# A change to a kernel

A Trainium2 kernel in Tile for eight cores. Each change is traced through the code before it is run; then its result is given, and at the end why.

## The inputs

From the reference program:

~~~python
kernel_name = 'mk_seq_preln_d1_jaxref_r8_a8774b'
~~~

The reference program's inputs, by name, type and shape, before any split over the cores:

~~~text
L0_attn_x: bfloat16 [16, 512, 128]
L0_attn_delta: bfloat16 [128, 16, 1]
L0_attn_alpha: bfloat16 [128, 16, 1]
L0_attn_beta: bfloat16 [128, 16, 1]
L0_attn_gamma: bfloat16 [128, 16]
L0_attn_omega: bfloat16 [128]
L0_ffn_wqkv: bfloat16 [2, 128, 1536]
L0_ffn_q_scale: bfloat16 [2, 64]
L0_ffn_k_scale: bfloat16 [2, 64]
L0_ffn_wo: bfloat16 [2, 512, 128]
L0_ffn_ln_g: bfloat16 [2, 128]
L0_ffn_ln_b: bfloat16 [2, 128]
L0_ffn_w1: bfloat16 [2, 128, 682]
L0_ffn_b1: bfloat16 [2, 682]
L0_ffn_w2: bfloat16 [2, 341, 128]
L0_ffn_b2: bfloat16 [2, 128]
~~~

## The kernel

This version passes the check below.

~~~python
import numpy as np
import ml_dtypes
import concourse.bass as bass
from concourse import mybir
F = mybir.dt.float32
B = mybir.dt.bfloat16
ACT = mybir.ActivationFunctionType
ALU = mybir.AluOpType
AX = mybir.AxisListType
NEG = -1.0e30
def input_shard_spec():
    return {"L0_attn_x": (("core_a", "core_b", "hbm"), None, None)}
def _consts():
    p = np.arange(128)
    c = {}
    eye = np.eye(128, dtype=np.float32)
    c["ident"] = eye
    c["mdl"] = (p[:, None] % 16 == np.arange(16)[None, :]).astype(np.float32)
    c["cmat"] = eye - 1.0 / 128
    c["oned"] = np.full((128, 128), 1.0 / 128, np.float32)
    R = np.zeros((128, 128), np.float32)
    for h in range(2):
        for d in range(32):
            R[h * 64 + d, h * 64 + d + 32] = -1.0
            R[h * 64 + d + 32, h * 64 + d] = 1.0
    c["rott"] = R.T.copy()
    ssel = np.zeros((128, 4, 32), np.float32)
    for k in range(4):
        ssel[:64, k, 2 * k] = 1
        ssel[64:, k, 2 * k + 1] = 1
    c["ssel"] = ssel.reshape(128, -1)
    q = np.arange(64)
    key = np.arange(128)
    m = np.where((key[None, :] - 64 > q[:, None]) | (key[None, :] < q[:, None]), NEG, 0.0)
    m0 = np.where(key[None, :] < 64, NEG, m)
    c["masks"] = np.concatenate([m, m], 0)
    c["masks0"] = np.concatenate([m0, m], 0)
    mtv = np.zeros((128, 10, 128), np.float32)
    for v in range(10):
        w, pr = (v // 2, v % 2) if v < 8 else (0, v - 8)
        mtv[:64, v] = m if v < 8 else m0
        mtv[64 + 8 * w + 4 * pr:64 + 8 * w + 4 * pr + 4, v] = 1
    c["mtv"] = mtv.reshape(128, -1)
    rr0 = np.zeros((128, 8, 64), np.float32)
    rr0[:64] = np.eye(64)[:, None, :]
    rr0 = rr0.reshape(128, 4, 128)
    for r in range(32):
        rr0[64 + r, r % 4] = 1
    c["rr0"] = rr0.reshape(128, -1)
    half = np.arange(0, 64, 2, dtype=np.float64)
    inv = 1.0 / 10000.0 ** (half / 64)
    t = np.arange(1024, dtype=np.float64)[:512]
    fr = inv[:, None] * t[None, :]
    base = (half + 0.4 * 64) / (1.4 * 64)
    sc = base[:, None] ** ((t[None, :] - 256) / 32.0)
    rep = lambda a: np.concatenate([a] * 4, 0)
    tabs = [np.cos(fr) * sc * 8, np.sin(fr) * sc * 8, np.cos(fr) / sc, np.sin(fr) / sc]
    c["tabs"] = np.stack([rep(a) for a in tabs], 1).reshape(128, -1)
    small = {}
    small["ident32"] = eye
    small["msel"] = (p[:, None] // 16 == np.arange(8)[None, :]).astype(np.float32)
    ar = np.arange(8)
    small["mjt"] = (ar[None, :, None] - (p // 16)[:, None, None] == ar[None, None, :]).astype(np.float32).reshape(128, 64)
    small["tau"] = np.tile(ar, (128, 1)).astype(np.float32)
    small["jp1"] = np.tile(np.arange(1, 9), (128, 1)).astype(np.float32)
    small["j7"] = (7 - p // 16)[:, None].astype(np.float32)
    small["l20"] = np.full((128, 1), 20 * np.log(2.0), np.float32)
    small["eps"] = np.full((128, 1), 1e-5, np.float32)
    return c, small
def _pack(d, dtype):
    off, parts, o = {}, [], 0
    for k, v in d.items():
        off[k] = (o, v.shape[1])
        parts.append(v)
        o += v.shape[1]
    return off, np.concatenate(parts, 1).astype(dtype)
def kernel(tc, ins, outs):
    nc = tc.nc
    V, A, G, T = nc.vector, nc.scalar, nc.gpsimd, nc.tensor
    with (
        tc.sbuf_pool(name="const", bufs=1) as cp,
        tc.psum_pool(name="ps", bufs=1) as pp,
        nc.allow_low_precision(reason="bf16 activations"),
    ):
        _body(tc, nc, V, A, G, T, cp, pp, ins, outs)
def _body(tc, nc, V, A, G, T, cp, pp, ins, outs):
    emx = tc.sbuf_pool(name="ema", bufs=1)
    wk = emx.__enter__()
    cb, cs = _consts()
    boff = {}
    bparts = []
    for ci, keys in enumerate((("ident", "mdl"), ("rott", "ssel", "tabs"), ("rr0", "masks", "masks0", "mtv", "cmat", "oned"))):
        off, dat = _pack({k: cb[k] for k in keys}, ml_dtypes.bfloat16)
        boff.update({k: (ci,) + v for k, v in off.items()})
        bparts.append(dat)
    soff, sdat = _pack(cs, np.float32)
    sdram = nc.inline_tensor(sdat, name="cf32")
    def one(dt=F, n=512):
        return pp.tile([128, n], dt, tag="one", bufs=3, name="one")
    def sb():
        return pp.tile([128, 512], F, tag="sb", bufs=4, name="sb")
    E = mybir.EngineType
    msx = tc.manual_schedule(engines={E.Activation})
    msx.__enter__()
    xt = wk.tile([128, 8, 128], B, name="xt")
    nc.sync.dma_start(out=xt[:], in_=ins["L0_attn_x"][:, :, :].rearrange("b (c j) d -> (b c) j d", j=8))
    par = cp.tile([128, 65], B, name="par")
    for i, nm in enumerate(["delta", "alpha", "beta"]):
        nc.scalar.dma_start(out=par[:, 16 * i:16 * i + 16], in_=ins["L0_attn_" + nm][:, :, :].rearrange("d n o -> d (n o)"))
    nc.scalar.dma_start(out=par[:, 48:64], in_=ins["L0_attn_gamma"][:, :])
    nc.scalar.dma_start(out=par[:, 64:65], in_=ins["L0_attn_omega"][:].unsqueeze(1))
    A.preload_act_table_set("natural_log_exp_and_others")
    sm = cp.tile([128, sdat.shape[1]], F, name="sm")
    nc.sync.dma_start(out=sm[:], in_=sdram[:, :])
    cbt = []
    for i, dat in enumerate(bparts):
        cbt.append(cp.tile([128, dat.shape[1]], B, name=f"cbt{i}"))
    def load_cb(i):
        nc.sync.dma_start(out=cbt[i][:], in_=nc.inline_tensor(bparts[i], name=f"cbf{i}")[:, :])
    load_cb(0)
    wqkv = [cp.tile([128, 1536], B, name=f"wqkv{l}") for l in range(2)]
    wo = [cp.tile([128, 4, 128], B, name=f"wo{l}") for l in range(2)]
    w1 = [cp.tile([128, 682], B, name=f"w1{l}") for l in range(2)]
    w2 = [cp.tile([128, 3, 128], B, name=f"w2{l}") for l in range(2)]
    def load_w(l):
        nc.sync.dma_start(out=wo[l][:], in_=ins["L0_ffn_wo"][l, :, :].rearrange("(k p) d -> p k d", p=128))
        nc.sync.dma_start(out=w1[l][:], in_=ins["L0_ffn_w1"][l, :, :])
        nc.sync.dma_start(out=w2[l][:, 0:2, :], in_=ins["L0_ffn_w2"][l, 0:256, :].rearrange("(k p) d -> p k d", p=128))
        nc.sync.dma_start(out=w2[l][0:85, 2, :], in_=ins["L0_ffn_w2"][l, 256:341, :])
    load_cb(1)
    nc.sync.dma_start(out=wqkv[0][:], in_=ins["L0_ffn_wqkv"][0, :, :])
    rows = cp.tile([22, 128], B, name="rows")
    G.memset(rows[:], 0.0)
    nc.sync.dma_start(out=rows[0:2, :].rearrange("l (h d) -> l h d", h=2), in_=ins["L0_ffn_q_scale"][:, :].unsqueeze(1).broadcast_to([2, 2, 64]))
    nc.sync.dma_start(out=rows[2:4, :].rearrange("l (h d) -> l h d", h=2), in_=ins["L0_ffn_k_scale"][:, :].unsqueeze(1).broadcast_to([2, 2, 64]))
    nc.sync.dma_start(out=rows[4:6, :], in_=ins["L0_ffn_ln_g"][:, :])
    nc.sync.dma_start(out=rows[6:8, :], in_=ins["L0_ffn_ln_b"][:, :])
    nc.sync.dma_start(out=rows[8:10, :], in_=ins["L0_ffn_b2"][:, :])
    b1v = ins["L0_ffn_b1"][:, :].rearrange("l (a c) -> (l a) c", a=2)
    for q in range(4):
        nc.sync.dma_start(out=rows[10 + 3 * q:12 + 3 * q, :], in_=b1v[q, 0:256].rearrange("(k p) -> k p", k=2))
    for q in range(4):
        nc.sync.dma_start(out=rows[12 + 3 * q:13 + 3 * q, 0:85], in_=b1v[q:q + 1, 256:341])
    load_cb(2)
    load_w(0)
    nc.sync.dma_start(out=wqkv[1][:], in_=ins["L0_ffn_wqkv"][1, :, :])
    load_w(1)
    def CB(k):
        i, o, n = boff[k]
        return cbt[i][:, o:o + n]
    def CS(k):
        o, n = soff[k]
        return sm[:, o:o + n]
    ident = CB("ident")
    mdl = CB("mdl")
    def ln_tok(src, dst, tag, act_js):
        st = wk.tile([128, 8, 6], F, name="st" + tag)
        mv = wk.tile([128, 8, 2], F, name="mv" + tag)
        rs = wk.tile([128, 8], F, name="rs" + tag)
        for j in range(8):
            V.bn_stats(st[:, j, :], src[:, j, :])
        for j in range(8):
            V.bn_aggr(mv[:, j, :], st[:, j, :])
        A.activation(rs[:], mv[:, :, 1], ACT.Ln, bias=CS("eps"))
        A.activation(rs[:], rs[:], ACT.Exp, scale=-0.5)
        nb = wk.tile([128, 8], F, name="nb" + tag)
        V.scalar_tensor_tensor(nb[:], mv[:, :, 0], -1.0, rs[:], op0=ALU.mult, op1=ALU.mult)
        for j in range(8):
            v = src[:, j, :].rearrange("p (g d) -> p g d", g=8)
            if j in act_js:
                A.activation(dst(j), v, ACT.Identity, scale=rs[:, j:j + 1], bias=nb[:, j:j + 1])
            else:
                V.tensor_scalar(dst(j), v, mv[:, j, 0:1], rs[:, j:j + 1], op0=ALU.subtract, op1=ALU.mult)
    xnj = wk.tile([128, 8, 8, 16], B, name="xnj")
    ln_tok(xt, lambda j: xnj[:, :, j, :], "a", (1, 4, 7))
    ups = one(B, 1024)
    for g in range(8):
        T.transpose(ups[:, 128 * g:128 * g + 128], xnj[:, g, :, :].rearrange("p j d -> p (j d)"), ident)
    sg = wk.tile([128, 32], F, name="sg")
    V.tensor_scalar_max(sg[:], par[:, 0:32], -87.0)
    A.activation(sg[:], sg[:], ACT.Exp, scale=-1.0)
    V.tensor_scalar(sg[:], sg[:], 1.0, None, op0=ALU.add)
    V.reciprocal(sg[:], sg[:])
    rh = wk.tile([128, 2, 16], F, name="rh")
    qt = wk.tile([128, 16], F, name="qt")
    V.tensor_tensor(qt[:], sg[:, 0:16], sg[:, 16:32], op=ALU.mult)
    V.tensor_scalar(qt[:], qt[:], -1.0, 1.0, op0=ALU.mult, op1=ALU.add)
    A.activation(rh[:, 0, :], qt[:], ACT.Ln)
    V.tensor_tensor(rh[:, 1, :], par[:, 32:48], par[:, 48:64], op=ALU.mult)
    V.scalar_tensor_tensor(rh[:, 1, :], rh[:, 1, :], 0.25, sg[:, 0:16], op0=ALU.mult, op1=ALU.mult)
    sel = wk.tile([128, 8, 8, 16], B, name="sel")
    G.tensor_copy(sel[:], ident.rearrange("p (g d) -> p g d", g=8).unsqueeze(2).broadcast_to([128, 8, 8, 16]))
    mexp = wk.tile([128, 16, 128], B, name="mexp")
    G.tensor_copy(mexp[:], mdl.unsqueeze(2).broadcast_to([128, 16, 128]))
    def spread(dst, src, n, nm):
        hi = wk.tile([128, n], B, name="hi" + nm)
        lo = wk.tile([128, n], B, name="lo" + nm)
        V.tensor_copy(hi[:], src)
        V.tensor_tensor(lo[:], src, hi[:], op=ALU.subtract)
        for g in range(8):
            w = sel[:, g, :, :].rearrange("p j d -> p (j d)")
            T.matmul(dst[:, g, :], w, hi[:], start=True, stop=False)
            T.matmul(dst[:, g, :], w, lo[:], start=False, stop=True)
    gpt = one()
    gp3 = gpt[:, 0:256].rearrange("p (g n) -> p g n", g=8)
    spread(gp3, rh[:].rearrange("p a n -> p (a n)"), 32, "a")
    e1 = wk.tile([128, 8, 8, 2], B, name="e1")
    A.activation(e1[:].rearrange("p e g h -> p g h e"), gp3[:, :, 0:16].rearrange("p g (h e) -> p g h e", h=2), ACT.Exp, scale=CS("j7"))
    U = wk.tile([128, 8, 128], B, name="U")
    A.activation(U[:].rearrange("p g c -> p (g c)"), ups[:], ACT.Copy)
    selt = wk.tile([128, 2, 16, 8], F, name="selt")
    lcs = wk.tile([128, 2, 16], F, name="lcs")
    for i in range(2):
        V.tensor_tensor(selt[:, i, :, :].rearrange("p (g h) e -> p g h e", h=2),
                        gp3[:, :, 16 * i:16 * i + 16].rearrange("p g (h e) -> p g h e", h=2),
                        CS("msel").unsqueeze(1).unsqueeze(1).broadcast_to([128, 8, 2, 8]), op=ALU.mult)
    V.reduce_sum(lcs[:].rearrange("p a b -> p (a b)"), selt[:].rearrange("p a b c -> p (a b) c"), axis=AX.X)
    q8 = wk.tile([128, 16], F, name="q8")
    A.activation(q8[:], lcs[:, 0, :], ACT.Exp, scale=8.0)
    D0 = wk.tile([128, 16, 2, 64], F, name="D0")
    for i in range(2):
        A.activation(D0[:, 8 * i:8 * i + 8, :, :].rearrange("p g b c -> p g (b c)"), q8[:, 8 * i:8 * i + 8].unsqueeze(2).broadcast_to([128, 8, 128]), ACT.Copy)
        G.memset(D0[:, 8 * i:8 * i + 8, :, 0:1], 0.0)
    W1 = wk.tile([128, 8, 16, 16], B, name="W1")
    V.tensor_tensor(W1[:], e1[:].rearrange("p e g h -> p e (g h)").unsqueeze(2).broadcast_to([128, 8, 16, 16]),
                    mexp[:, :, 0:16].unsqueeze(1).broadcast_to([128, 8, 16, 16]), op=ALU.mult)
    H = wk.tile([128, 2056], B, name="H")
    G.memset(H[:, 0:1], 0.0)
    sps = []
    for half in range(2):
        sp = [sb(), sb()]
        for i in range(8):
            gn = half * 8 + i
            T.matmul(sp[i // 4][:, (i % 4) * 128:(i % 4) * 128 + 128], W1[:, :, :, gn].rearrange("p e d -> p (e d)"), U[:, gn // 2, :], start=True, stop=True)
        sps.append(sp)
    kx = wk.tile([128, 8, 16], F, name="kx")
    G.tensor_tensor(kx[:], rh[:, 0, :].unsqueeze(1).broadcast_to([128, 8, 16]), CS("tau").unsqueeze(2).broadcast_to([128, 8, 16]), op=ALU.mult)
    A.activation(kx[:], kx[:], ACT.Exp)
    G.tensor_tensor(kx[:], kx[:], rh[:, 1, :].unsqueeze(1).broadcast_to([128, 8, 16]), op=ALU.mult)
    kl = wk.tile([128, 8], F, name="kl")
    V.reduce_sum(kl[:], kx[:], axis=AX.X)
    V.tensor_tensor(kl[:, 0:1], kl[:, 0:1], par[:, 64:65], op=ALU.add)
    e2 = wk.tile([128, 16, 8], F, name="e2")
    V.tensor_tensor(e2[:], lcs[:, 0, :].unsqueeze(2).broadcast_to([128, 16, 8]), CS("jp1").unsqueeze(1).broadcast_to([128, 16, 8]), op=ALU.mult)
    A.activation(e2[:], e2[:], ACT.Exp)
    e2b = wk.tile([128, 16, 8], B, name="e2b")
    V.tensor_tensor(e2b[:], e2[:], lcs[:, 1, :].unsqueeze(2).broadcast_to([128, 16, 8]), op=ALU.mult)
    k3p = one()
    k3v = k3p[:, 0:64].rearrange("p (g t) -> p g t", g=8)
    spread(k3v, kl[:], 8, "b")
    def scan(half):
        for q in range(2):
            o = half * 1024 + q * 512
            V.tensor_tensor_scan(H[:, 1 + o:1 + o + 512], D0[:].rearrange("p g b c -> p (g b c)")[:, o:o + 512],
                                 sps[half][q][:], 0.0, op0=ALU.mult, op1=ALU.add)
    scan(0)
    W2 = wk.tile([128, 16, 128], B, name="W2")
    k3m = wk.tile([128, 8, 8, 8], F, name="k3m")
    k3 = wk.tile([128, 64], B, name="k3")
    W3 = wk.tile([128, 16, 64], B, name="W3")
    V.tensor_tensor(k3m[:], k3v.unsqueeze(2).broadcast_to([128, 8, 8, 8]), CS("mjt").rearrange("p (j t) -> p j t", j=8).unsqueeze(1).broadcast_to([128, 8, 8, 8]), op=ALU.mult)
    V.reduce_sum(k3[:], k3m[:].rearrange("p g j t -> p (g j) t"), axis=AX.X)
    V.tensor_tensor(W3[:], k3[:].unsqueeze(1).broadcast_to([128, 16, 64]), mexp[:, :, 0:64], op=ALU.mult)
    V.tensor_tensor(W2[:], e2b[:].rearrange("p a j -> p (a j)").unsqueeze(1).broadcast_to([128, 16, 128]), mexp[:], op=ALU.mult)
    scan(1)
    G.memset(H[:, 0:1024].rearrange("p (a c) -> p a c", c=64)[:, :, 0:1], 0.0)
    G.memset(H[:, 1024:2048].rearrange("p (a c) -> p a c", c=64)[:, :, 0:1], 0.0)
    yp = [sb(), sb()]
    x1 = cp.tile([128, 8, 128], F, name="x1")
    for hf in range(2):
        for g in range(4 * hf, 4 * hf + 4):
            o = yp[g // 4][:, (g % 4) * 128:(g % 4) * 128 + 128]
            T.matmul(o, U[:, g, :], W3[:, :, 8 * g:8 * g + 8].rearrange("p d j -> p j d"), start=True, stop=False)
            for nh in range(2):
                gn = 2 * g + nh
                T.matmul(o, H[:, gn * 128:gn * 128 + 128], W2[:, :, 8 * gn:8 * gn + 8].rearrange("p d j -> p j d"), start=False, stop=nh == 1)
        V.tensor_tensor(x1[:].rearrange("p j (g d) -> p g j d", g=8)[:, 4 * hf:4 * hf + 4],
                        yp[hf][:].rearrange("p (g j d) -> p g j d", g=4, j=8),
                        xt[:].rearrange("p j (g d) -> p g j d", g=8)[:, 4 * hf:4 * hf + 4], op=ALU.add)
    tp_ = one(B, 1024)
    T.transpose(tp_[:, 0:22], rows[:], ident[0:22, 0:22])
    cf = cp.tile([128, 22], F, name="cf")
    V.tensor_copy(cf[:], tp_[:, 0:22])
    lbb = cp.tile([128, 2], B, name="lbb")
    V.tensor_copy(lbb[:], tp_[:, 6:8])
    tabs, w1f, w1c, b1f = [], [], [], []
    for l in range(2):
        tabs.append(cp.tile([128, 4, 512], B, name=f"tb{l}"))
        w1c.append(cp.tile([128, 682], B, name=f"w1c{l}"))
        w1f.append(cp.tile([128, 682], B, name=f"w1f{l}"))
        b1f.append(cp.tile([128, 6], F, name=f"b1f{l}"))
    def mktab(l):
        for i in range(4):
            V.tensor_scalar(tabs[l][:, i, :], CB("tabs")[:, 512 * i:512 * i + 512], cf[:, l + 2 * (i // 2):l + 2 * (i // 2) + 1], None, op0=ALU.mult)
    def mkw1(l):
        V.tensor_scalar(w1f[l][:], w1[l][:], cf[:, 4 + l:5 + l], None, op0=ALU.mult)
        for hf in range(2):
            wc = one()
            T.matmul(wc[:, 0:341], CB("cmat"), w1f[l][:, 341 * hf:341 * hf + 341], start=True, stop=True)
            V.tensor_copy(w1c[l][:, 341 * hf:341 * hf + 341], wc[:, 0:341])
        bp = one()
        for ag in range(2):
            for k in range(3):
                n = 128 if k < 2 else 85
                o = 341 * ag + 128 * k
                T.matmul(bp[0:n, 3 * ag + k:3 * ag + k + 1], w1[l][:, o:o + n], lbb[:, l:l + 1], start=True, stop=True)
        for (lo, hi, c0, c1) in [(0, 128, 0, 2), (0, 128, 3, 5), (0, 85, 2, 3), (0, 85, 5, 6)]:
            V.tensor_tensor(b1f[l][lo:hi, c0:c1], bp[lo:hi, c0:c1], cf[lo:hi, 10 + 6 * l + c0:10 + 6 * l + c1], op=ALU.add)
    mktab(0)
    x2 = wk.tile([128, 8, 128], B, name="x2")
    ln_tok(x1, lambda j: x2[:, j, :].rearrange("p (g d) -> p g d", g=8), "b", (1, 4, 7))
    xps = one(B, 1024)
    for j in range(8):
        T.transpose(xps[:, 128 * j:128 * j + 128], x2[:, j, :], ident)
    X = cp.tile([128, 1024], F, name="X")
    for b in range(2):
        A.activation(X[:, 512 * b:512 * b + 512].rearrange("p (c j) -> p j c", j=8), xps[:].rearrange("p (j c) -> p j c", j=8)[:, :, 64 * b:64 * b + 64], ACT.Copy)
    emx.__exit__(None, None, None)
    wkx = tc.sbuf_pool(name="work", bufs=1, reuse_waits="tile")
    wk = wkx.__enter__()
    Rr, VA, VB, KF = [], [], [], []
    for b in range(2):
        t = cp.tile([96, 512], B, name=f"Rr{b}")
        G.tensor_copy(t[0:64, :], CB("rr0")[0:64, :])
        Rr.append(t)
        va = cp.tile([128, 4, 8, 65], B, name=f"VA{b}")
        vb = cp.tile([128, 4, 8, 65], B, name=f"VB{b}")
        kf = cp.tile([128, 4, 576], B, name=f"KF{b}")
        G.memset(va[:, :, :, 64:65], 1.0)
        G.memset(vb[0:64, 0, :, :], 0.0)
        G.memset(kf[:, :, 0:64], 0.0)
        VA.append(va); VB.append(vb); KF.append(kf)
    osb = cp.tile([128, 1024], B, name="osb")
    ssp = pp.tile([128, 512], F, tag="ssp", bufs=1, name="ssp")
    HA, HF = [], []
    for b in range(2):
        for lst, nm in ((HA, "ha"), (HF, "hf")):
            t = wk.tile([128, 512], B, name=f"{nm}{b}")
            G.memset(t[64:128, 0:1], 0.0)
            lst.append(t)
    def shift_in(b, h):
        xb = X[:, 512 * b:512 * b + 512]
        G.tensor_copy(h[0:64, :], xb[0:64, :])
        A.activation(h[64:128, 1:512], xb[64:128, 0:511], ACT.Copy)
    def attn(l, b):
        h = HA[b]
        shift_in(b, h)
        va, vb, kf, rr = VA[b], VB[b], KF[b], Rr[b]
        tb = tabs[l]
        rab = wk.tile([128, 8, 2, 512], B, name=f"rab{b}")
        sqs = {}
        rnb = wk.tile([128, 8, 512], B, name=f"rnb{b}")
        yield 0.6
        def ss(k):
            co = 256 * b + 128 * (k // 4)
            for g in range(4):
                T.matmul(ssp[32 * g:32 * g + 32, co:co + 128], CB("ssel")[:, 32 * (k % 4):32 * (k % 4) + 32], sqs[k][:, 128 * g:128 * g + 128],
                         start=k % 4 == 0, stop=k % 4 == 3, tile_position=(0, 32 * g), skip_group_check=True)
        def rnorm(hf):
            co = 256 * b + 128 * hf
            ssm = wk.tile([128, 128], F, name=f"ssm{b}", bufs=2)
            V.tensor_scalar_max(ssm[:], ssp[:, co:co + 128], 1e-24)
            A.activation(ssm[:], ssm[:], ACT.Ln, scale=2.0**40)
            rn = wk.tile([128, 128], B, name=f"rn{b}", bufs=2)
            A.activation(rn[:], ssm[:], ACT.Exp, scale=-0.5, bias=CS("l20"))
            rd = tc.dram_tile([32, 4, 128], B, name=f"rd{l}{b}{hf}")
            nc.sync.dma_start(out=rd[:].rearrange("r g t -> g r t"), in_=rn[:])
            for pr in range(2):
                nc.sync.dma_start(out=rnb[64 * pr:64 * pr + 64, 4 * hf:4 * hf + 4, :],
                                  in_=rd[pr:8:2, :, :].rearrange("r g t -> r (g t)").unsqueeze(0).broadcast_to([64, 4, 512]))
        def vproj(i):
            vp = one()
            T.matmul(vp[:], h[:, 128 * i:128 * i + 128], wqkv[l][:, 1024:1536], start=True, stop=True)
            A.activation(va[:, i, :, 0:64], vp[:].rearrange("p (h d) -> p h d", h=8), ACT.Copy)
        for k in range(8):
            qp = one()
            qc = wk.tile([128, 512], B, name=f"qc{b}", bufs=3)
            T.matmul(qp[:], wqkv[l][:, 128 * k:128 * k + 128], h[:], start=True, stop=True)
            A.activation(qc[:], qp[:], ACT.Copy)
            sq = sqs[k] = wk.tile([128, 512], B, name=f"sq{b}", bufs=5)
            if k in (3, 7):
                V.tensor_tensor(sq[:], qc[:], qc[:], op=ALU.mult)
            else:
                G.tensor_tensor(sq[:], qc[:], qc[:], op=ALU.mult)
            i = 2 * (k // 4)
            V.tensor_tensor(rab[:, k, :, :], qc[:].unsqueeze(1).broadcast_to([128, 2, 512]), tb[:, i:i + 2, :], op=ALU.mult)
            if k >= 2:
                ss(k - 2)
            if k == 5:
                rnorm(0)
            yield 1.0
        vproj(0)
        ss(6)
        ss(7)
        rnorm(1)
        yield 1.0
        for i in range(1, 4):
            vproj(i)
            yield 0.6
        nc.sync.dma_start(out=vb[64:128, :, :, :], in_=va[0:64, :, :, :])
        nc.sync.dma_start(out=vb[0:64, 1:4, :, :], in_=va[64:128, 0:3, :, :])
        qf = wk.tile([128, 4, 512], B, name=f"qf{b}")
        for k in range(8):
            rp = one()
            T.matmul(rp[:], ident, rab[:, k, 0, :], start=True, stop=False)
            T.matmul(rp[:], CB("rott"), rab[:, k, 1, :], start=False, stop=True)
            dst = qf[:, k, :] if k < 4 else kf[:, k - 4, 64:576]
            V.tensor_tensor(dst, rp[:], rnb[:, k, :], op=ALU.mult)
            yield 0.7
        mx = wk.tile([128, 4, 8], F, name=f"mx{b}")
        for w in range(4):
            s = [sb(), sb()]
            for pr in range(2):
                T.matmul(s[pr][:], ident, CB("masks0" if w == 0 else "masks").unsqueeze(1).broadcast_to([128, 4, 128]), start=True, stop=True)
            for k in range(4):
                for w2 in range(2):
                    for pr in range(2):
                        t0 = 64 * (2 * w + w2)
                        T.matmul(s[pr][64 * w2:64 * w2 + 64, 128 * k:128 * k + 128], qf[64 * pr:64 * pr + 64, k, t0:t0 + 64],
                                 kf[64 * pr:64 * pr + 64, k, t0:t0 + 128], start=False, stop=True, skip_group_check=True)
            for pr in range(2):
                V.reduce_max(mx[:, w, 4 * pr:4 * pr + 4], s[pr][:].rearrange("p (b c) -> p b c", c=128), axis=AX.X)
            yield 1.2
        mxb = wk.tile([128, 32], B, name=f"mxb{b}")
        V.tensor_scalar_mul(mxb[:], mx[:].rearrange("p a b -> p (a b)"), -1.0)
        mp = one()
        T.matmul(mp[64:96, 0:128], mxb[:], ident, start=True, stop=True, tile_position=(0, 64))
        V.tensor_tensor(rr[64:96, :].rearrange("p (k f) -> p k f", k=4), mp[64:96, 0:128].unsqueeze(1).broadcast_to([32, 4, 128]),
                        CB("rr0")[64:96, :].rearrange("p (k f) -> p k f", k=4), op=ALU.mult)
        yield 1.5
        oT = wk.tile([128, 4, 512], B, name=f"oT{b}")
        pts, obs = [None] * 4, [None] * 4
        def sT(w):
            s = [sb(), sb()]
            for pr in range(2):
                mt = lambda v: CB("mtv")[0:96, 128 * v:128 * v + 128]
                if w == 0:
                    for w2 in range(2):
                        T.matmul(s[pr][:].rearrange("p (k w q) -> p k w q", k=4, w=2)[:, :, w2, :], mt(8 + pr if w2 == 0 else pr),
                                 rr[:].rearrange("p (k w q) -> p k w q", k=4, w=2)[:, :, w2, :], start=w2 == 0, stop=True, skip_group_check=True)
                else:
                    T.matmul(s[pr][:], mt(2 * w + pr), rr[:], start=True, stop=True)
            for k in range(4):
                for w2 in range(2):
                    for pr in range(2):
                        t0 = 64 * (2 * w + w2)
                        o = (2 * k + w2) * 64
                        T.matmul(s[pr][:, o:o + 64], kf[64 * pr:64 * pr + 64, k, t0:t0 + 128],
                                 qf[64 * pr:64 * pr + 64, k, t0:t0 + 64], start=False, stop=True, skip_group_check=True)
            pt = wk.tile([128, 2, 4, 2, 64], B, name=f"pt{b}", bufs=2)
            for pr in range(2):
                A.activation(pt[:, pr, :, :, :].rearrange("p k w q -> p (k w q)"), s[pr][:], ACT.Exp)
            pts[w] = pt
        def av_(w):
            pt = pts[w]
            av = [sb(), sb()]
            ob = wk.tile([128, 4, 2, 64], B, name=f"ob{b}", bufs=2)
            for pr in range(2):
                for k in range(4):
                    for w2 in range(2):
                        vv = va if w2 == 1 else vb
                        T.matmul(av[pr][64 * w2:64 * w2 + 64, 65 * k:65 * k + 65], pt[:, pr, k, w2, :], vv[:, w, 2 * k + pr, :], start=True, stop=True)
                av4 = av[pr][:, 0:260].rearrange("p (k d) -> p k d", d=65)
                rc = wk.tile([128, 4, 1], F, name=f"rc{b}", bufs=2)
                V.reciprocal(rc[:], av4[:, :, 64:65])
                V.tensor_tensor(ob[:, :, pr, :], av4[:, :, 0:64], rc[:].broadcast_to([128, 4, 64]), op=ALU.mult)
            obs[w] = ob
        def ot_(w):
            tp = one(B, 1024)
            for k in range(4):
                T.transpose(tp[:, 128 * k:128 * k + 128], obs[w][:, k, :, :].rearrange("p a d -> p (a d)"), ident)
            A.activation(oT[:, :, 128 * w:128 * w + 128], tp[:, 0:512].rearrange("p (k t) -> p k t", k=4), ACT.Copy)
        for w in range(6):
            if w < 4:
                sT(w)
            if 1 <= w < 5:
                av_(w - 1)
            if w >= 2:
                ot_(w - 2)
            yield 1.6
        wop = one()
        for k in range(4):
            T.matmul(wop[:], wo[l][:, k, :], oT[:, k, :], start=k == 0, stop=k == 3)
        xb = X[:, 512 * b:512 * b + 512]
        V.tensor_tensor(xb, wop[:], xb, op=ALU.add)
        yield 1.5
    def ffn(l, b):
        h = HF[b]
        shift_in(b, h)
        yield 1.0
        xc = one()
        T.matmul(xc[:], CB("cmat"), h[:], start=True, stop=True)
        sq = wk.tile([128, 512], B, name=f"fsq{b}")
        A.activation(sq[:], xc[:], ACT.Square)
        yield 1.0
        vp = one()
        T.matmul(vp[:], CB("oned"), sq[:], start=True, stop=True)
        lv = wk.tile([128, 512], F, name=f"flv{b}")
        A.activation(lv[:], vp[:], ACT.Ln, bias=CS("eps"))
        rs = wk.tile([128, 512], B, name=f"frs{b}")
        A.activation(rs[:], lv[:], ACT.Exp, scale=-0.5)
        yield 1.5
        hn = wk.tile([128, 512], B, name=f"fhn{b}")
        V.tensor_tensor(hn[:], h[:], rs[:], op=ALU.mult)
        gt = wk.tile([128, 3, 512], B, name=f"gt{b}")
        ge = wk.tile([128, 3, 512], B, name=f"ge{b}")
        yield 0.5
        for k in range(3):
            n = 128 if k < 2 else 85
            gp_ = one()
            T.matmul(gp_[0:n, :], w1c[l][:, 341 + 128 * k:341 + 128 * k + n], hn[:], start=True, stop=True)
            A.activation(ge[0:n, k, :], gp_[0:n, :], ACT.Gelu, bias=b1f[l][0:n, 3 + k:4 + k])
        if not (l == 1 and b == 1):
            A.preload_act_table_set("natural_log_exp_and_others")
        yield 2.5
        for k in range(3):
            n = 128 if k < 2 else 85
            ap_ = one()
            T.matmul(ap_[0:n, :], w1c[l][:, 128 * k:128 * k + n], hn[:], start=True, stop=True)
            V.scalar_tensor_tensor(gt[0:n, k, :], ap_[0:n, :], b1f[l][0:n, k:k + 1], ge[0:n, k, :], op0=ALU.add, op1=ALU.mult)
            yield 0.7
        xb = X[:, 512 * b:512 * b + 512]
        if l == 0:
            op = one()
            for k in range(3):
                n = 128 if k < 2 else 85
                T.matmul(op[:], w2[l][0:n, k, :], gt[0:n, k, :], start=k == 0, stop=k == 2)
            V.scalar_tensor_tensor(xb, op[:], cf[:, 8 + l:9 + l], xb, op0=ALU.add, op1=ALU.add)
        else:
            xc_ = wk.tile([128, 512], B, name=f"xcb{b}")
            G.tensor_scalar(xc_[:], xb, cf[:, 9:10], None, op0=ALU.add)
            op = [sb(), sb()]
            for j in range(8):
                o = op[j // 4][64 * b:64 * b + 64, (j % 4) * 128:(j % 4) * 128 + 128]
                T.matmul(o, xc_[:, j::8], ident, start=True, stop=False)
                for k in range(3):
                    n = 128 if k < 2 else 85
                    T.matmul(o, gt[0:n, k, j::8], w2[l][0:n, k, :], start=False, stop=k == 2)
            for hf in range(2):
                V.tensor_tensor(osb[64 * b:64 * b + 64, 512 * hf:512 * hf + 512], op[hf][64 * b:64 * b + 64, :],
                                x1[64 * b:64 * b + 64, 4 * hf:4 * hf + 4, :].rearrange("p j d -> p (j d)"), op=ALU.add)
        yield 1.0
    def stream(b):
        for l in range(2):
            yield from attn(l, b)
            if b == 0:
                mkw1(l)
                if l == 0:
                    mktab(1)
            yield from ffn(l, b)
    g = [stream(0), stream(1)]
    vt = [0.0, 6.0]
    for x in g[0]:
        vt[0] += x
        while vt[1] < vt[0]:
            vt[1] += next(g[1])
    every = wk.tile([128, 8, 2, 512], B, name="rab0")[:].rearrange("p r h f -> p r (h f)")
    msx.__exit__(None, None, None)
    ccx = tc.collective(replica_groups=[list(range(8))], shared_outs=[every], sems=2)
    cc = ccx.__enter__()
    cc.remote_dma_broadcast_einops(every[0:64, :, :], osb[0:64, :], remote_sem=cc.sems[0], repeat="R p f -> S p R f")
    msx = tc.manual_schedule(engines={E.Activation})
    msx.__enter__()
    for x in g[1]:
        pass
    msx.__exit__(None, None, None)
    cc.remote_dma_broadcast_einops(every[64:128, :, :], osb[64:128, :], remote_sem=cc.sems[1], repeat="R p f -> S p R f")
    o = outs[0][:, :, :].rearrange("(r b) (c j) d -> b c r (j d)", b=2, j=8)
    for b in range(2):
        cc.wait_inc(cc.sems[b], 16, acquire=[every[64 * b:64 * b + 64, :, :]])
    ccx.__exit__(None, None, None)
    for b in range(2):
        for r in range(4):
            (nc.sync if r % 2 else nc.scalar).dma_start(out=o[b, :, 2 * r:2 * r + 2, :], in_=every[64 * b:64 * b + 64, 2 * r:2 * r + 2, :])
    wkx.__exit__(None, None, None)
~~~

## The check

Each version is built for the chip and then run in the instruction-level simulator with its race detector on. The run must end, and the outputs must be finite and agree with the reference within bounds. A version can fail by a data race, a semaphore race, a deadlock, NaN or inf, wrong values, a read of memory that it has not written, or a refusal by the build. The simulator fills memory that was never written with NaN and refuses most reads of bytes that still belong to an earlier tile. Tile gives a tile its slot at its first write; tiles of one tag take their slots in the order in which the code first writes them, while other ready work may be reordered; a deadlock over slots is found when the kernel is built.

## Change 1, to the kernel above

~~~diff
--- before.py
+++ after.py
@@ -331,7 +331,11 @@
         G.memset(kf[:, :, 0:64], 0.0)
         VA.append(va); VB.append(vb); KF.append(kf)
     osb = cp.tile([128, 1024], B, name="osb")
-    ssp = pp.tile([128, 512], F, tag="ssp", bufs=1, name="ssp")
+    spw = pp.tile([128, 512], F, tag="ssp", bufs=1, name="ssp")
+    ssp, warm = spw[:, 0:256], spw[:, 256:512]
+    def keep_warm(n):
+        for _ in range(n):
+            T.matmul(warm, ident, wqkv[0][:, 0:256], start=True, stop=True)
     HA, HF = [], []
     for b in range(2):
         for lst, nm in ((HA, "ha"), (HF, "hf")):
@@ -352,12 +356,12 @@
         rnb = wk.tile([128, 8, 512], B, name=f"rnb{b}")
         yield 0.6
         def ss(k):
-            co = 256 * b + 128 * (k // 4)
+            co = 128 * b
             for g in range(4):
                 T.matmul(ssp[32 * g:32 * g + 32, co:co + 128], CB("ssel")[:, 32 * (k % 4):32 * (k % 4) + 32], sqs[k][:, 128 * g:128 * g + 128],
                          start=k % 4 == 0, stop=k % 4 == 3, tile_position=(0, 32 * g), skip_group_check=True)
         def rnorm(hf):
-            co = 256 * b + 128 * hf
+            co = 128 * b
             ssm = wk.tile([128, 128], F, name=f"ssm{b}", bufs=2)
             V.tensor_scalar_max(ssm[:], ssp[:, co:co + 128], 1e-24)
             A.activation(ssm[:], ssm[:], ACT.Ln, scale=2.0**40)
@@ -552,8 +556,10 @@
     vt = [0.0, 6.0]
     for x in g[0]:
         vt[0] += x
+        keep_warm(2)
         while vt[1] < vt[0]:
             vt[1] += next(g[1])
+            keep_warm(2)
     every = wk.tile([128, 8, 2, 512], B, name="rab0")[:].rearrange("p r h f -> p r (h f)")
     msx.__exit__(None, None, None)
     ccx = tc.collective(replica_groups=[list(range(8))], shared_outs=[every], sems=2)
@@ -562,7 +568,7 @@
     msx = tc.manual_schedule(engines={E.Activation})
     msx.__enter__()
     for x in g[1]:
-        pass
+        keep_warm(2)
     msx.__exit__(None, None, None)
     cc.remote_dma_broadcast_einops(every[64:128, :, :], osb[64:128, :], remote_sem=cc.sems[1], repeat="R p f -> S p R f")
     o = outs[0][:, :, :].rearrange("(r b) (c j) d -> b c r (j d)", b=2, j=8)
~~~

### Trace

1. The hunks, in order.
 - Hunk 1: tile `spw` takes the one slot of tag "ssp" ([128, 512] fp32 = 2 KiB per partition, one bank). `ssp` becomes columns 0-255 and `warm` columns 256-511. `keep_warm(n)` issues n matmuls into `warm`.
 - Hunk 2: `co` becomes `128 * b` in `ss` and `rnorm`, so both halves `hf` of a stream share 128 columns.
 - Hunk 3: `keep_warm(2)` after each step of `g[0]`, and after each step of `g[1]` inside the while loop.
 - Hunk 4: `keep_warm(2)` replaces `pass` in the tail loop over `g[1]`. No semaphore is added.

2. Space and operand legality. PSUM holds tag "one" 3 banks, "sb" 4, "ssp" 1: 8 of 8, unchanged. `warm` is [128, 256] fp32. `ident` is [128, 128] bf16 and `wqkv[0][:, 0:256]` is [128, 256] bf16, so M=128 and N=256, within one bank. Slicing the AP `ssp` again, as in `ssp[32 * g:32 * g + 32, co:co + 128]`, reaches columns 0-127 for b=0 and 128-255 for b=1. All in bounds.

3. Who writes the operands of `keep_warm`? `ident` comes from `load_cb(0)`, and `wqkv[0]` from its `nc.sync.dma_start`; both are in pool `cp`, which stays open to the end. `warm` is never read. No unwritten read arises here.

4. Does sharing 128 columns between halves lose data? Stream b traces `ss(3)` and then `rnorm(0)` at k=5. `ss(4)`, with `start=k % 4 == 0`, comes at k=6. `rnorm(0)` reads `ssp[:, co:co + 128]` on the Vector engine, and `ss(4)` then overwrites the same bytes, a tracked write after read. `ss(7)` precedes `rnorm(1)`. Hunk 2 closes by itself.

5. Can a `warm` matmul collide with `V.tensor_scalar_max(ssm[:], ssp[:, co:co + 128], 1e-24)` in the same bank? Both belong to the one tensor `spw`, and Tile serializes two engines on one bank of a tensor. No collision follows.

6. What do the written-bits do? The `warm` matmul has `start=True` and outputs on all 128 partitions, hence on all four quadrants. The Trainium skill's PSUM page says that such a first matmul clears the bits of the whole 2 KiB bank on each quadrant written, whichever columns it writes, while the data stay. A later matmul without start overwrites wherever the bit is clear. Question: is a group in columns 0-255 open when a warm matmul runs?

7. First trips of `g[0]`. Step 0 (`yield 0.6`): vt[0]=0.6, two warms. k=0: 1.6, two warms. k=1: 2.6, two warms. k=2: `ss(0)` starts the group in columns 0-127, `yield 1.0`, vt[0]=3.6, then two warms clear the bits of that group. k=3: `ss(1)` has `start=False`; bits clear, so it overwrites. Two warms follow. k=4: `ss(2)` overwrites. Two warms. k=5: `ss(3)` overwrites, and `rnorm(0)` reads.

8. Did the old code meet the same hazard between streams? vt[1] starts at 6.0, so stream 1 takes its first step only once vt[0] is near 6.6. Its k=0 and k=1 steps follow stream 0's k=6 and k=7. Its k=2 step, with `ss(0)`, follows stream 0's step that issues `ss(6)`, `ss(7)` and `rnorm(1)`. The starts of the two streams thus fell outside each other's open groups. The stagger protected the bank; the warm matmuls come after every step and have no such gap.

9. Might scheduling move the warms away from the open groups? They depend only on early loads. However, they write the same bank of the same tensor as `ss`, and Tile keeps two TensorE instructions on one bank in queue order. That leaves the warm pair between `ss(0)` and `ss(1)`. Only `E.Activation` is under `manual_schedule`, but the shared bank carries the order here. A warm traced after a `rnorm` read cannot move above that read either, so hoisting everything to the prologue is not open.

10. What does `ssp` hold at `rnorm(0)`? `ssel` block k has ones only in output rows 2k and 2k+1 of 32. `ss(3)` therefore writes sums in rows 6 and 7 and exact zeros in the other rows. Rows 0-5 (q chunks 0, 1, 2) are lost, replaced by 0 rather than left unwritten, so this is no NaN fill. Second half: `ss(4)` starts, warms clear; `ss(5)` overwrites, warms clear; `ss(6)` overwrites; `ss(7)` follows with no yield between and accumulates. Rows 4-7 survive, and rows 0-3 (k chunks 0 and 1) are 0.

11. Follow the zeros. `V.tensor_scalar_max(..., 1e-24)` gives 1e-24. Ln with `scale=2.0**40` gives ln(1.1e-12) = -27.5. Exp with scale -0.5 and bias 20 ln 2 = 13.86 gives exp(27.6), about 1e12. This is finite, and bf16 holds it. `rnb` then multiplies unnormalised q and k of chunks 0 and 1 by about 1e12 each.

12. Scores of those heads become about 1e24 times an ordinary dot product: finite in fp32, and still below the 1e30 of `NEG`. `mx` takes the maximum in fp32; `mxb` is bf16, which rounds with relative error up to about 2^-9. At 1e24 the error is around 1e21.

13. In `sT` the PSUM receives minus the rounded maximum, then the scores. Where the rounding went down, the top entry is near +1e21, and `A.activation(..., ACT.Exp)` gives inf. Where it went up, every entry of a row can be hugely negative: all exponentials are 0, the ones column 64 of `va`/`vb` sums to 0, `V.reciprocal` gives inf, and 0 times inf is NaN. Inf over inf in the first case is NaN too. With many rows, both signs occur. In the passing code the norms keep scores small, so the bf16 rounding was harmless.

14. Remaining places. The final loop's `keep_warm(2)` adds matmuls inside the collective block, touching only `spw`; `every` and `osb` are not involved, and the two `wait_inc` counts are unchanged. `keep_warm` lacks `skip_group_check=True` while `ss` has it. Whether the builder would object is not shown by the printed lines; each warm is a complete group with start and stop, and the passing mask matmuls into `s[pr]` are of that form.

15. Weighing. Hunk 2, space and ordering close. The fault is the `start=True` of `warm` in the bank of an open group: it silently reduces the sums of squares to the last contributions. Wrong values come first inside PSUM, but the zeroed norms inflate scores to 1e24 and the softmax then yields inf and NaN in the first attention of stream 0, well before any output comparison. The forecast is NaN or inf, with plain wrong values as the lesser alternative.

Verdict before the run: it produces NaN or inf (chance of passing: 4 in 100).

### Result

The version produced NaN or inf.

~~~text
concourse.bass_interp.WorkerFailure: Worker process crashed during simulation: 1 (exit code 1), 2 (exit code 1), 3 (exit code 1), 4 (exit code 1), 5 (exit code 1), 6 (exit code 1), 7 (exit code 1), 8 (exit code 1)
Worker 1 raised bass_rust.NonfiniteError: dt.float32@sb_971_set:[[512, 128], [1, 512]]_acted has 200 nonfinite elements, 0.30517578125%
(The other workers' errors are in this exception's `raised`, and on stderr.)
~~~

## Trying a fix

Steps 6, 7 and 13 found this: `warm` restarts the bank inside open `ss` groups. Worker 1's message names tile `sb_971`, 128 by 512, with 200 nonfinite elements of 65536, and "acted"; likely `A.activation(..., ACT.Exp)` over `s[pr][:]` in `sT`. The seven other errors are not printed.

~~~diff
--- before.py
+++ after.py
@@ -334,7 +334,8 @@
     spw = pp.tile([128, 512], F, tag="ssp", bufs=1, name="ssp")
     ssp, warm = spw[:, 0:256], spw[:, 256:512]
+    T.matmul(warm, ident, wqkv[0][:, 0:256], start=True, stop=True)
     def keep_warm(n):
         for _ in range(n):
-            T.matmul(warm, ident, wqkv[0][:, 0:256], start=True, stop=True)
+            T.matmul(warm, ident, wqkv[0][:, 0:256], start=False, stop=True, skip_group_check=True)
     HA, HF = [], []
     for b in range(2):
~~~

One started matmul fills `warm` before any `ss` group opens. Later warms clear no bits: they add, or overwrite after an `ss` start, and set bits only in columns 256-511. The unread sums stay finite. PSUM remains at 8 banks. The group check is passed the same way as in `ss`. Remaining risks are the tail warms inside the collective block, which the first failure may have hidden, and the scheduling of the added TensorE work. Chance of passing: 86 in 100.

The patched version passed the check.

The pass confirms that warms without the start flag leave the `ss` groups whole, and that the tail warms, which now skip the group check, raise nothing. The patch cures the fault and gives up nothing of the change. The two streams' own starts still share the bank, held apart by the 6.0 stagger alone. That the first warm precedes every group rests on queue order. No hunk was tested alone, and the patched version was not run on a chip.

## Why change 1 failed

The deciding rule is the Trainium skill's, from its PSUM page: a start clears the written-bits of the whole bank on each quadrant written, even where the columns are disjoint. Before the change the only starts in this bank were those of `ss`, kept apart by the 6.0 stagger. A chip would be harmed too: the page measured this overwrite on trn2, with wrong numbers and no error. The stop on nonfinite values is the checker's.

The trace in hindsight. The forecast was right. Steps 6, 7 and 10 decided it: the start flag's whole-bank clear, the warm pair between successive `ss` calls, and the rows that survive. The numbers recount: vt[0] is 3.6 after `ss(0)`, ln(1.1e-12) is about -27.5, and exp(27.6) is about 1e12.

Step 11 is incomplete: q chunk 2 also loses its norm, so the scores of its heads become about 1e12 times too large, against 1e24 for chunks 0 and 1. Step 12's bound is half of what it should be: bf16 keeps 8 significant bits, so rounding errs by up to 2^-8. At 1e24 the error is still of order 1e21, and the argument stands. Of step 13's two routes, the first result fits the overflow in Exp; the zero-sum reciprocal is not what the message reports. The failing run settles step 14's doubt about `skip_group_check` for the warms it reached, since it ran past them without it and stopped on the nonfinite values instead.

Step 9 lets the shared bank carry the order: two TensorE instructions on one bank get queue order only, and that is all the step needs. That the queue held the warm pair between `ss(0)` and `ss(1)` is inferred, and both results fit it: only the warms' flags and one early started warm differ in the patched version. No second fault showed.

To carry over. When a filler matmul with the start flag is added, check whether any accumulation group in the same PSUM bank and quadrants stays open across the points where it is issued; disjoint columns do not protect the group.
